# A change to a kernel

A Trainium2 kernel in raw Bass. Each change is traced through the code before it is run; then its result is given, and at the end why.

## The inputs

The reference program's inputs, by name, type and shape:

~~~text
L0_attn_x: float32 [32, 256, 128]
L0_attn_Wq: float32 [128, 128]
L0_attn_bq: float32 [128]
L0_attn_Wk: float32 [128, 128]
L0_attn_bk: float32 [128]
L0_attn_Wv: float32 [128, 128]
L0_attn_bv: float32 [128]
L0_attn_Wo: float32 [128, 128]
L0_attn_bo: float32 [128]
L0_ffn_w_router: float32 [128, 8]
L0_ffn_w1: float32 [8, 128, 256]
L0_ffn_w3: float32 [8, 128, 256]
L0_ffn_w2: float32 [8, 256, 128]
L0_ffn_sw1: float32 [128, 256]
L0_ffn_sw3: float32 [128, 256]
L0_ffn_sw2: float32 [256, 128]
~~~

## The kernel

This version passes the check below. Parts that the changes do not touch are left out, as marked.

~~~python
from contextlib import ExitStack
import concourse.bass as bass
from concourse import mybir
F32 = mybir.dt.float32
F32R = mybir.dt.float32r
BF16 = mybir.dt.bfloat16
U32 = mybir.dt.uint32
ALU = mybir.AluOpType
ACT = mybir.ActivationFunctionType
AX = mybir.AxisListType
P = 128
BANK = 512
NJ = 4
ROWS = P // NJ
EPS = 1e-5
MASKED = -3.0e38
def program(nc, x, wq, bq, wk, bk, wv, bv, wo, bo, w_router, w1, w3, w2, sw1, sw3, sw2, out):
    B, S, D = x.shape
    E, _, HID = w1.shape
    HD = 8
    H = D // HD
    NG = H // NJ
    SEQS = 2
    T = SEQS * S
    NT = T // P
    QT = S // P
    GROUPS = B // SEQS
    NE = E + 1
    NH = HID // P
    STEPS = NE * NH
    PAIRS = NG * SEQS * NJ // 2
    UNITS = SEQS * 3
    SLOTS = 4
    SCALE = float(HD) ** -0.5
    ONE = 3 * HD
    assert D == P and T == BANK and QT == 2 and NH == 2 and GROUPS % 2 == 0 and E == 8
    x_v = x.rearrange("(g s) (t p) d -> g p (s t) d", s=SEQS, p=P)
    out_v = out.rearrange("(g s) (t p) d -> g p (s t) d", s=SEQS, p=P)
    with ExitStack() as ctx:
        def sb(name, shape, dt=F32):
# ... lines 41 to 47 stand in the diff
        wraw = sb("wraw", [P, 4, P])
        wqk = sb("wqk", [P, 2, P])
        wqkhi, wqklo = sb("wqkhi", [P, 2, P], F32R), sb("wqklo", [P, 2, P], F32R)
        wvr = sb("wvr", [P, P + E])
        woT = sb("woT", [P, P])
        bqk = sb("bqk", [P, 2])
        bv_b, bo_b = sb("bv_b", [P, P]), sb("bo_b", [P, P])
        ident, identb = sb("ident", [P, P]), sb("identb", [P, P], BF16)
        causal = sb("causal", [P, 4, P], BF16)
        onerow = sb("onerow", [P, 1])
        iota8 = sb("iota8", [P, E])
        minushalf = sb("minushalf", [P, NT])
        xin = [sb(f"xin{i}", [P, NT, D]) for i in range(2)]
# ... lines 61 to 64 left out
        xT = [sb(f"xT{i}", [P, T]) for i in range(2)]
        xThi = [sb(f"xThi{i}", [P, T], F32R) for i in range(2)]
        xTlo = [sb(f"xTlo{i}", [P, T], F32R) for i in range(2)]
        qkhi = [sb(f"qkhi{i}", [P, T], F32R) for i in range(2)]
        qklo = [sb(f"qklo{i}", [P, T], F32R) for i in range(2)]
        qst = sb("qst", [P, NG, T], F32R)
        qm = sb("qm", [P, NG, T], F32R)
        kbd = sb("kbd", [P, NG, NJ, T], F32R)
        va = [sb(f"va{i}", [P, NT, H, ROWS]) for i in range(2)]
        mx = sb("mx", [P, NG, NT, NJ])
        mcol = sb("mcol", [P, 2, NT, P])
        pt = sb("pt", [P, SLOTS, 2, 3 * P])
        oT = sb("oT", [P, NG, T])
        rec, on = sb("rec", [P, NT, H]), sb("on", [P, NT, D])
# ... lines 79 to 82 left out
        gate1, gate2 = sb("gate1", [P, NT]), sb("gate2", [P, NT])
        hot1, hot2 = sb("hot1", [P, NT, E]), sb("hot2", [P, NT, E])
        cw1, cw2, cw = sb("cw1", [P, NT, E]), sb("cw2", [P, NT, E]), sb("cw", [P, NT, E])
        act1 = [sb(f"act1_{i}", [P, T]) for i in range(2)]
# ... lines 87 to 97 stand in the diff
        waited = sem("waited")
        x_in = [sem(f"x_in{i}") for i in range(2)]
        stored = [sem(f"stored{i}") for i in range(2)]
# ... lines 101 to 107 left out
        xT_copied = sem("xT_copied")
        xT_hi = sem("xT_hi")
        xT_split = sem("xT_split")
        qk_full = sem("qk_full")
        qk_hi = sem("qk_hi")
        qk_split = sem("qk_split")
        qk_stacked = sem("qk_stacked")
# ... lines 115 to 119 left out
        qk_scores = sem("qk_scores")
        max_done = sem("max_done")
# ... lines 122 to 124 left out
        kq_scores = sem("kq_scores")
        exp_done = sem("exp_done")
# ... lines 127 to 129 left out
        oN_full = sem("oN_full")
# ... lines 131 to 134 left out
        h1_full = sem("h1_full")
        h3_full = sem("h3_full")
        silu_done = sem("silu_done")
        hid_done = sem("hid_done")
        y_full = sem("y_full")
        y_added = sem("y_added")
# ... lines 141 to 154 stand in the diff
            return M[USES.index(use) % 2]
        def freed(use, n, group):
            at = USES.index(use)
            before = [k for k in range(at % 2, at, 2) if (group if USES[k] in FINISH else n) is not None]
            if before:
                kind, k = USES[before[-1]]
                base = n if (kind, k) not in FINISH else group
            elif group is None:
                return None
            else:
                kind, k = USES[len(USES) - 2 + at % 2]
                base = group
# ... lines 167 to 169 left out
        def bank_free(pe, use, n, group):
            wait = freed(use, n, group)
            if wait:
                pe.wait_ge(*wait)
# ... lines 174 to 180 left out
        def x_count(n, par):
            return None if n is None else 8 * n + (8 if par else 16)
        block = ctx.enter_context(nc.Block())
        @block.sync
# ... lines 185 to 194 stand in the diff
                    sp.dma_start(bqk[ROWS * j:ROWS * j + ROWS, n:n + 1],
                                 b[ROWS * j:ROWS * j + ROWS].rearrange("(g d) -> d g", d=HD),
# ... lines 197 to 226 stand in the diff
                    sp.dma_start(xin[par][:], x_v[bass.ds(n + 1, 1)].rearrange("o p t d -> (o p) t d"))\
                      .then_inc(x_in[par], 16)
                sp.wait_ge(y_added, 1 + YADDS * (group + 1))
                sp.dma_start(out_v[bass.ds(group, 1)].rearrange("o p t d -> (o p) t d"), res[par][:])\
                  .then_inc(stored[par], 16)
            over_groups(sp, step)
            for s in stored:
# ... lines 234 to 255 stand in the diff
                                        bo_b[:].unsqueeze(1).broadcast_to([P, NT, D]), ALU.add).then_inc(xres_done, 1)
# ... lines 257 to 266 stand in the diff
                diag = pt[:, p % SLOTS, :, 0:2 * P]
                nc.gpsimd.affine_select(out=diag, in_=diag, compare_op=ALU.is_ge, fill=0.0, base=0,
                                        pattern=[[0, 2], [0, 2], [1, P]], channel_multiplier=-1).then_inc(p_masked, 1)
            def step(n, group, par):
# ... lines 271 to 292 stand in the diff
            def hi_of_qk(n):
                for o in range(2):
                    act.wait_ge(qk_full, 2 * n + o + 1)
                    if o == 0 and not (isinstance(n, int) and n == 0):
                        act.wait_ge(qk_stacked, STACKS * n)
                    nc.scalar.activation(qkhi[o][:], bank(("qk", o))[:], ACT.Identity,
# ... lines 299 to 329 stand in the diff
                act.wait_ge(o_full, NG * group + g + 1)
                nc.scalar.activation(oT[:, g, :], Y[g % 2][:], ACT.Copy).then_inc(o_copied, 1)
            over_groups(act, step)
        @block.vector
# ... lines 334 to 361 stand in the diff
                    nc.vector.bn_stats(stats[:, t, :], xin[par][:, t, :]).then_inc(stats_done, 1)
                dve.wait_ge(stats_done, NT * (n + 1))
                dve.sem_inc(waited)
# ... lines 365 to 367 left out
                nc.vector.tensor_scalar(vareps[:], mv[:, :, 1], EPS, None, ALU.add).then_inc(var_done, 1)
            def norm_apply(n, par):
                dve.wait_ge(rstd_done, n + 1)
                for t in range(NT):
                    nc.vector.tensor_scalar(xn[:, t, :], xin[par][:, t, :], mv[:, t, 0:1], rstd[:, t:t + 1],
                                            ALU.subtract, ALU.mult).then_inc(xn_done, 1)
# ... lines 374 to 379 stand in the diff
                                               in1=qkhi[o][:].bitcast(F32), op0=ALU.add, op1=ALU.subtract)\
                  .then_inc(qk_split, 1)
            def copy_v(n, par, k):
                dve.wait_ge(vr_full, 2 * n + k + 1)
                src = bank(("vr", k))[:, 0:2 * (P + E)].rearrange("p (t c) -> p t c", t=2)
                for t in range(2):
                    last = nc.vector.tensor_tensor(va[par][:, 2 * k + t, :, 0:HD],
                                                   src[:, t, 0:P].rearrange("p (h d) -> p h d", d=HD),
                                                   bv_b[:].rearrange("p (h d) -> p h d", d=HD), ALU.add)
                last.then_inc(v_copied, 1)
                nc.vector.tensor_copy(lg[par][:, 2 * k:2 * k + 2, :], src[:, :, P:P + E]).then_inc(lg_copied, 1)
            def route_top(group, par):
                dve.wait_ge(lg_copied, 2 * (group + 1))
                dve.sem_inc(waited)
# ... lines 394 to 402 left out
            def route_gates(group):
# ... lines 404 to 410 left out
                nc.vector.tensor_scalar(gden[:], expgap[:], 1.0, None, ALU.add).then_inc(routed, 1)
# ... lines 412 to 414 left out
                nc.vector.tensor_tensor(cw1[:], hot1[:], gate1[:].unsqueeze(2).broadcast_to([P, NT, E]),
                                        ALU.mult)
                nc.vector.tensor_tensor(gate2[:], expgap[:], gate1[:], ALU.mult).then_inc(routed, 1)
                dve.wait_ge(routed, k + 5)
                nc.vector.tensor_tensor(cw2[:], hot2[:], gate2[:].unsqueeze(2).broadcast_to([P, NT, E]),
# ... lines 420 to 435 stand in the diff
                                        ALU.mult).then_inc(m_split, 1)
                dve.wait_ge(m_split, 2 * (NG * n + g) + 1)
                nc.vector.scalar_tensor_tensor(out=cols[:, :, :, ONE + 1].bitcast(F32R), in0=mx[:, g], scalar=-1.0,
                                               in1=cols[:, :, :, ONE], op0=ALU.mult,
                                               op1=ALU.subtract).then_inc(m_split, 1)
            def add_max(n, g):
# ... lines 442 to 447 stand in the diff
                r = rec[:, t, :].rearrange("p (g j) -> p g j", j=NJ)
                nc.vector.reciprocal(r, src[:, :, :, HD]).then_inc(rec_done, 1)
                dve.wait_ge(rec_done, NT * group + t + 1)
                nc.vector.tensor_tensor(on[:, t, :].rearrange("p (j g d) -> p g j d", g=NG, d=HD), src[:, :, :, 0:HD],
                                        r.unsqueeze(3).broadcast_to([P, NG, NJ, HD]), ALU.mult).then_inc(on_done, 1)
            def hidden(group, s):
                dve.wait_ge(h3_full, STEPS * group + s + 1)
                dve.wait_ge(silu_done, STEPS * group + s + 1)
                nc.vector.tensor_tensor(hid[s // NH % 2][:, s % NH, :], act1[s % 2][:], A[s % 2][:, 1, :],
                                        ALU.mult).then_inc(hid_done, 1)
            def add_expert(group, par, e):
                dve.wait_ge(y_full, NE * group + e + 1)
                if e == 0:
                    dve.wait_ge(xres_done, group + 1)
                if e < E:
                    for t in range(NT):
# ... lines 464 to 466 left out
                        nc.vector.scalar_tensor_tensor(out=acc[:, t, :], in0=Y[e % 2][:, t * D:(t + 1) * D],
                                                       scalar=cw[:, t, e:e + 1], in1=before[:, t, :],
                                                       op0=ALU.mult, op1=ALU.add).then_inc(y_added, 1)
                else:
                    dve.wait_ge(y_added, 1 + YADDS * group + NT * E)
                    dve.wait_ge(stored[par], 16 + 8 * group - (8 if par else 0))
                    nc.vector.tensor_tensor(res[par][:], acc[:], Y[e % 2][:].rearrange("p (t d) -> p t d", d=D),
# ... lines 474 to 524 stand in the diff
            last.then_inc(wT_ready, 1)
            def three(o, hi, lo, xhi, xlo):
                nc.tensor.matmul(o, hi, xhi, start=True, stop=False)
                nc.tensor.matmul(o, hi, xlo, start=False, stop=False)
                return nc.tensor.matmul(o, lo, xhi, start=False, stop=True)
            def transpose_x(n, group):
                bank_free(pe, ("xT", 0), n, group)
                pe.wait_ge(xn_done, NT * (n + 1))
                for t in range(NT):
                    last = nc.tensor.transpose(bank(("xT", 0))[:, t * P:(t + 1) * P], xn[:, t, :], ident[:])
                last.then_inc(xT_full, 1)
            def project_qk(n, group, par):
                pe.wait_ge(xT_split, n + 1)
                for o in range(2):
                    bank_free(pe, ("qk", o), n, group)
# ... lines 540 to 545 stand in the diff
                        last = nc.tensor.matmul(bank(("vr", k))[:, t * (P + E):(t + 1) * (P + E)],
# ... lines 547 to 579 stand in the diff
            def pair_scores(group, p):
                g, b, j0 = of_pair(p)
                if p == 0:
                    pe.wait_ge(hid_done, 1 + STEPS * group)
                if p % 4 == 0:
                    pe.wait_ge(qm_done, NG * group + g + 1)
                if p >= 2:
                    pe.wait_ge(exp_done, PAIRS * group + p - 1)
                for a in range(2):
                    o = A[p % 2][:, a, 0:3 * P].rearrange("p (c q) -> p c q", q=P)
                    for kt, columns in ((1, o[:, 0:2]), (0, o[:, 0:3:2])):
                        last = nc.tensor.matmul(columns, kbd[:, g, j0 + a, b * S + kt * P:b * S + (kt + 1) * P],
                                                qm[:, g, b * S:(b + 1) * S].rearrange("p (c q) -> p c q", q=P),
                                                start=True, stop=True)
                last.then_inc(kq_scores, 1)
            def pair_output(group, par, p):
# ... lines 596 to 599 left out
                if p % 4 == 0 and g >= 2:
                    pe.wait_ge(o_copied, NG * group + g - 1)
                pe.wait_ge(p_masked, PAIRS * group + p + 1)
                for a in range(2):
                    j = j0 + a
                    o = Y[g % 2][ROWS * j:ROWS * (j + 1), b * S:(b + 1) * S]
                    h = NG * j + g
                    pr = pt[:, p % SLOTS, a, :].rearrange("p (c q) -> p c q", q=P)
                    nc.tensor.matmul(o.rearrange("p (c q) -> p c q", q=P), va[par][:, QT * b, h, :], pr[:, 0:3:2],
                                     start=True, stop=False)
                    last = nc.tensor.matmul(o[:, P:2 * P], va[par][:, QT * b + 1, h, :], pr[:, 1],
# ... lines 611 to 628 stand in the diff
                else:
                    pe.wait_ge(y_added, 1 + YADDS * group + NT * (e - 1))
                pe.wait_ge(hid_done, 1 + STEPS * group + NH * (e + 1))
                if e == NE - 1:
                    pe.wait_ge(onT_copied, group + 1)
                for t in range(NT):
                    o, c = Y[e % 2][:, t * D:(t + 1) * D], slice(t * P, (t + 1) * P)
                    for hh in range(NH):
                        last = nc.tensor.matmul(o, hid[e % 2][:, hh, c], w2s[:, e, hh, :], start=(hh == 0),
                                                stop=(hh == NH - 1 and e < NE - 1))
# ... lines 639 to 652 stand in the diff
                for t in range(NT):
                    last = nc.tensor.transpose(bank(("onT", 0))[:, t * P:(t + 1) * P], on[:, t, :], ident[:])
                last.then_inc(onT_full, 1)
# ... lines 656 to 701 stand in the diff
        "L0_attn_bo", "L0_ffn_w_router", "L0_ffn_w1", "L0_ffn_w3", "L0_ffn_w2", "L0_ffn_sw1", "L0_ffn_sw3",
        "L0_ffn_sw2"]
def kernel(**inputs):
# ... lines 705 to 718 left out
~~~

## The check

Each version is built for the chip and then run in the instruction-level simulator with its race detector on. The run must end, and the outputs must be finite and agree with the reference within bounds. A version can fail by a data race, a semaphore race, a deadlock, NaN or inf, wrong values, a read of memory that it has not written, or a refusal by the build. The simulator fills memory that was never written with NaN and refuses most reads of bytes that still belong to an earlier tile.

## Change 1, to the kernel above

~~~diff
--- before.py
+++ after.py
@@ -41,7 +41,6 @@
             return ctx.enter_context(nc.sbuf_tensor(name, shape, dt))
         def sem(name):
             return ctx.enter_context(nc.semaphore(name))
-        w13 = sb("w13", [P, NE, HID])
         w1hi, w1lo = sb("w1hi", [P, NE, HID], F32R), sb("w1lo", [P, NE, HID], F32R)
         w3hi, w3lo = sb("w3hi", [P, NE, HID], F32R), sb("w3lo", [P, NE, HID], F32R)
         w2s = sb("w2s", [P, NE, NH, D])
@@ -87,11 +86,14 @@
         hid = [sb(f"hid{i}", [P, NH, T]) for i in range(2)]
         acc = sb("acc", [P, NT, D])
         res = [sb(f"res{i}", [P, NT, D]) for i in range(2)]
+        w1raw = pt[:].rearrange("p s a c -> p (s a c)")[:, 0:NE * HID].rearrange("p (e h) -> p e h", h=HID)
+        w3raw = w2s[:].rearrange("p e a d -> p e (a d)")
         A = [ctx.enter_context(nc.psum_tensor(f"A{i}", [P, 2, BANK], F32)) for i in range(2)]
         Y = [ctx.enter_context(nc.psum_tensor(f"Y{i}", [P, BANK], F32)) for i in range(2)]
         M = [ctx.enter_context(nc.psum_tensor(f"M{i}", [P, BANK], F32)) for i in range(2)]
         d_watt, d_wexp, d_w2, d_bias = sem("d_watt"), sem("d_wexp"), sem("d_w2"), sem("d_bias")
-        c_pool, c_dve, c_ones = sem("c_pool"), sem("c_dve"), sem("c_ones")
+        c_ident, c_small, c_kzero = sem("c_ident"), sem("c_small"), sem("c_kzero")
+        c_va, c_zero, c_onerow, c_ones = sem("c_va"), sem("c_zero"), sem("c_onerow"), sem("c_ones")
         wT_ready, wT_copied = sem("wT_ready"), sem("wT_copied")
         wqk_hi, wqk_split = sem("wqk_hi"), sem("wqk_split")
         wexp_hi, wexp_split = sem("wexp_hi"), sem("wexp_split")
@@ -141,14 +143,18 @@
         STACKS = 16 * 2 * NJ * 3
         ROUTE = 2 * NT + 9
         YADDS = E * NT + 1
-        FIRST = 3
-        USES = [("xT", 0), ("qk", 0), ("qk", 1), ("vr", 0), ("vr", 1)]
+        PER_SLOT = 2
+        X_AT, V_AT, QK_AT = 2, 4, 7
+        FIRST = 4
+        SLOTS_G = UNITS // PER_SLOT
+        USES = [("xT", 0), ("vr", 0), ("vr", 1), ("qk", 0), ("qk", 1)]
         USES += [("oN", t) for t in range(NT)] + [("onT", 0)]
         FINISH = set(USES[5:])
-        for g in range(NG + 1):
+        for slot in range(NG * SLOTS_G + 1):
+            g, k = divmod(slot, SLOTS_G)
             if g < NG:
-                USES += [("scores", UNITS * g + k) for k in range(UNITS)]
-            if g > 0:
+                USES += [("scores", PER_SLOT * slot + u) for u in range(PER_SLOT)]
+            if g > 0 and k == 0:
                 USES += [("mT", g - 1)]
         assert len(USES) % 2 == 0
         def bank(use):
@@ -185,10 +191,9 @@
         def _(sp):
             for s in stored:
                 sp.sem_inc(s, 16)
+            sp.dma_start(xin[0][:], x_v[0]).then_inc(x_in[0], 16)
             for n, w in enumerate((wq, wk, wv, wo)):
                 sp.dma_start(wraw[:, n, :], w).then_inc(d_watt, 16)
-            sp.dma_start(xin[0][:], x_v[0]).then_inc(x_in[0], 16)
-            sp.dma_start(xin[1][:], x_v[1]).then_inc(x_in[1], 16)
             sp.dma_start(wvr[:, P:P + E], w_router).then_inc(d_watt, 16)
             for n, b in enumerate((bq, bk)):
                 for j in range(NJ):
@@ -197,30 +202,41 @@
                                  allow_slow_non_contiguous=True).then_inc(d_bias, 16)
             for b, t in ((bv, bv_b), (bo, bo_b)):
                 sp.dma_start(t[:], b.partition_broadcast(P)).then_inc(d_bias, 16)
-            sp.dma_start(w13[:, 0:E, :], w1.rearrange("e d h -> d e h")).then_inc(d_wexp, 16)
-            sp.dma_start(w13[:, E, :], sw1).then_inc(d_wexp, 16)
-            for e in range(E):
-                sp.dma_start(w2s[:, e], w2[e].rearrange("(a p) d -> p a d", p=P)).then_inc(d_w2, 16)
-            sp.dma_start(w2s[:, E], sw2.rearrange("(a p) d -> p a d", p=P)).then_inc(d_w2, 16)
-            def stack(n):
-                for o, (dst, parts) in enumerate(((qst, (qkhi, qkhi, qklo)), (kbd, (qkhi, qklo, qkhi)))):
-                    sp.wait_ge(qk_split, 2 * n + o + 1)
-                    for j in range(NJ):
-                        for r in range(3):
-                            at = ROWS * j + HD * r
-                            to = dst[at:at + HD] if o == 0 else dst[at:at + HD, :, j, :]
-                            sp.dma_start(to.bitcast(F32), parts[r][o][ROWS * j:ROWS * j + ROWS, :].bitcast(F32)).then_inc(qk_stacked, 16)
+            for raw, w, sw in ((w1raw, w1, sw1), (w3raw, w3, sw3)):
+                sp.dma_start(raw[:, 0:E, :], w.rearrange("e d h -> d e h")).then_inc(d_wexp, 16)
+                sp.dma_start(raw[:, E, :], sw).then_inc(d_wexp, 16)
+            sp.dma_start(xin[1][:], x_v[1]).then_inc(x_in[1], 16)
+            def stack(o, dst, parts):
+                for j in range(NJ):
+                    for r in range(3):
+                        at = ROWS * j + HD * r
+                        to = dst[at:at + HD] if o == 0 else dst[at:at + HD, :, j, :]
+                        sp.dma_start(to.bitcast(F32), parts[r][o][ROWS * j:ROWS * j + ROWS, :].bitcast(F32))\
+                          .then_inc(qk_stacked, 16)
+            def stack_q(n):
+                sp.wait_ge(qk_split, 2 * n + 1)
+                stack(0, qst, (qkhi, qkhi, qklo))
+            def stack_k(n, group):
+                sp.wait_ge(qk_split, 2 * n + 2)
+                sp.sem_inc(waited)
+                if group is None:
+                    sp.wait_ge(c_ones, NJ)
+                else:
+                    sp.wait_ge(kq_scores, PAIRS * (group + 1))
+                stack(1, kbd, (qkhi, qklo, qkhi))
             def step(n, group, par):
                 if group is None:
-                    sp.wait_ge(c_ones, NJ)
-                    stack(n)
-                    sp.wait_ge(wexp_split, 1)
-                    sp.dma_start(w13[:, 0:E, :], w3.rearrange("e d h -> d e h")).then_inc(d_wexp, 16)
-                    sp.dma_start(w13[:, E, :], sw3).then_inc(d_wexp, 16)
+                    sp.wait_ge(c_zero, 1)
+                    stack_q(n)
+                    stack_k(n, group)
+                    sp.wait_ge(wexp_split, 2)
+                    for e in range(E):
+                        sp.dma_start(w2s[:, e], w2[e].rearrange("(a p) d -> p a d", p=P)).then_inc(d_w2, 16)
+                    sp.dma_start(w2s[:, E], sw2.rearrange("(a p) d -> p a d", p=P)).then_inc(d_w2, 16)
                     return
                 if n is not None:
-                    sp.wait_ge(kq_scores, PAIRS * (group + 1))
-                    stack(n)
+                    stack_q(n)
+                    stack_k(n, group)
                 if n is not None and not (isinstance(n, int) and n == GROUPS - 1):
                     sp.wait_ge(xn_done, NT * (group + 1))
                     sp.wait_ge(xres_done, group + 1)
@@ -234,22 +250,20 @@
                 sp.wait_ge(s, 16 + 16 * GROUPS // 2)
         @block.gpsimd
         def _(pool):
-            nc.gpsimd.memset(ident[:], 0.0).then_inc(c_pool, 1)
-            nc.gpsimd.memset(identb[:], 0.0).then_inc(c_pool, 1)
-            nc.gpsimd.memset(causal[:], 0.0).then_inc(c_pool, 1)
-            pool.wait_ge(c_pool, 3)
-            for m in (ident, identb):
-                nc.gpsimd.affine_select(out=m[:], in_=m[:], compare_op=ALU.not_equal, fill=1.0, base=0,
-                                        pattern=[[-1, P]], channel_multiplier=1).then_inc(c_pool, 1)
+            nc.gpsimd.memset(ident[:], 0.0).then_inc(c_ident, 1)
+            nc.gpsimd.memset(identb[:], 0.0).then_inc(c_small, 1)
+            nc.gpsimd.memset(causal[:], 0.0).then_inc(c_small, 1)
+            pool.wait_ge(c_ident, 1)
+            nc.gpsimd.affine_select(out=ident[:], in_=ident[:], compare_op=ALU.not_equal, fill=1.0, base=0,
+                                    pattern=[[-1, P]], channel_multiplier=1).then_inc(c_ident, 1)
+            nc.gpsimd.memset(minushalf[:], -0.5).then_inc(c_small, 1)
+            pool.wait_ge(c_small, 3)
+            nc.gpsimd.affine_select(out=identb[:], in_=identb[:], compare_op=ALU.not_equal, fill=1.0, base=0,
+                                    pattern=[[-1, P]], channel_multiplier=1).then_inc(c_small, 1)
             nc.gpsimd.affine_select(out=causal[:], in_=causal[:], compare_op=ALU.is_ge, fill=MASKED, base=0,
-                                    pattern=[[0, 4], [-1, P]], channel_multiplier=1).then_inc(c_pool, 1)
+                                    pattern=[[0, 4], [-1, P]], channel_multiplier=1).then_inc(c_small, 1)
             nc.gpsimd.iota(iota8[:], pattern=[[1, E]], base=0, channel_multiplier=0,
-                           allow_small_or_imprecise_dtypes=True).then_inc(c_pool, 1)
-            nc.gpsimd.memset(minushalf[:], -0.5).then_inc(c_pool, 1)
-            nc.gpsimd.memset(qst[:].bitcast(F32), 0.0).then_inc(c_pool, 1)
-            nc.gpsimd.memset(kbd[:].bitcast(F32), 0.0).then_inc(c_pool, 1)
-            nc.gpsimd.memset(mcol[:], 0.0).then_inc(c_pool, 1)
-            pool.wait_ge(d_bias, 16 * (2 * NJ + 2))
+                           allow_small_or_imprecise_dtypes=True).then_inc(c_small, 1)
             def xres_of(n, par, count):
                 pool.wait_ge(x_in[par], count)
                 nc.gpsimd.tensor_tensor(xres[par][:], xin[par][:],
@@ -257,10 +271,6 @@
             def inverse_deviation(n):
                 pool.wait_ge(var_done, n + 1)
                 nc.gpsimd.tensor_tensor(rstd[:], vareps[:], minushalf[:], ALU.pow).then_inc(rstd_done, 1)
-            def split_x(n, par):
-                pool.wait_ge(xT_hi, n + 1)
-                nc.gpsimd.tensor_tensor(xTlo[par][:], xT[par][:], xThi[par][:].bitcast(F32),
-                                        ALU.subtract).then_inc(xT_split, 1)
             def mask(group, p):
                 pool.wait_ge(exp_done, PAIRS * group + p + 1)
                 pool.sem_inc(waited)
@@ -271,22 +281,19 @@
                 count = x_count(n, 1 - par)
                 if group is None:
                     inverse_deviation(n)
+                    nc.gpsimd.memset(kbd[:].bitcast(F32), 0.0).then_inc(c_kzero, 1)
+                    pool.wait_ge(d_bias, 16 * (2 * NJ + 2))
                     xres_of(n, 1 - par, count)
-                    split_x(n, 1 - par)
                     return
                 for p in range(PAIRS):
                     if p == 0 and n is not None:
                         inverse_deviation(n)
                     mask(group, p)
-                    if p == 5 and n is not None:
-                        xres_of(n, 1 - par, count)
-                    if p == 6 and n is not None:
-                        split_x(n, 1 - par)
+                if n is not None:
+                    xres_of(n, 1 - par, count)
             over_groups(pool, step)
         @block.scalar
         def _(act):
-            act.wait_ge(wT_copied, 2)
-            nc.scalar.activation(wqkhi[:], wqk[:], ACT.Copy).then_inc(wqk_hi, 1)
             def split_x(n, par):
                 act.wait_ge(xT_copied, n + 1)
                 nc.scalar.activation(xThi[par][:], bank(("xT", 0))[:], ACT.Copy).then_inc(xT_hi, 1)
@@ -299,31 +306,34 @@
                                          bias=bqk[:, o:o + 1]).then_inc(qk_hi, 1)
             def step(n, group, par):
                 if group is None:
+                    act.wait_ge(wT_copied, 2)
+                    nc.scalar.activation(wqkhi[:], wqk[:], ACT.Copy).then_inc(wqk_hi, 1)
+                    split_x(n, 1 - par)
                     act.wait_ge(d_bias, 16 * (2 * NJ + 2))
-                    split_x(n, 1 - par)
                     hi_of_qk(n)
-                    for k, hi in enumerate((w1hi, w3hi)):
+                    for k, (hi, raw) in enumerate(((w1hi, w1raw), (w3hi, w3raw))):
                         act.wait_ge(d_wexp, 32 * (k + 1))
-                        nc.scalar.activation(hi[:], w13[:], ACT.Copy).then_inc(wexp_hi, 1)
+                        nc.scalar.activation(hi[:], raw, ACT.Copy).then_inc(wexp_hi, 1)
                     return
                 for p in range(PAIRS):
                     act.wait_ge(kq_scores, PAIRS * group + p + 1)
                     nc.scalar.activation(pt[:, p % SLOTS], A[p % 2][:, :, 0:3 * P], ACT.Exp, scale=SCALE)\
                       .then_inc(exp_done, 1)
-                    if p == 2:
+                    if p == 1:
                         act.wait_ge(routed, ROUTE * group + 2 * NT + 2)
                         nc.scalar.activation(expgap[:], gap[:], ACT.Exp).then_inc(gap_exp, 1)
-                    if p == 5 and n is not None:
+                    if p == X_AT and n is not None:
                         split_x(n, 1 - par)
-                    if p == 9 and n is not None:
+                    if p == QK_AT + 1 and n is not None:
                         hi_of_qk(n)
                     if p % 4 == 2 and p > 4:
                         copy_o(act, group, p // 4 - 1)
-                copy_o(act, group, NG - 1)
                 for s in range(STEPS):
                     act.wait_ge(h1_full, STEPS * group + s + 1)
                     nc.scalar.activation(act1[s % 2][:], A[s % 2][:, 0, :], ACT.Silu).then_inc(silu_done, 1)
-                    if s == 3:
+                    if s == 0:
+                        copy_o(act, group, NG - 1)
+                    if s == 2:
                         act.wait_ge(onT_full, group + 1)
                         nc.scalar.activation(onT[:], bank(("onT", 0))[:], ACT.Copy).then_inc(onT_copied, 1)
             def copy_o(act, group, g):
@@ -334,28 +344,32 @@
         def _(dve):
             dve.sem_inc(hid_done)
             dve.sem_inc(y_added)
-            for i in range(2):
-                nc.vector.memset(va[i][:], 0.0).then_inc(c_dve, 1)
-            dve.wait_ge(c_dve, 2)
-            for i in range(2):
-                nc.vector.memset(va[i][:, :, :, HD:HD + 1], 1.0).then_inc(c_dve, 1)
-            dve.wait_ge(c_pool, 11)
-            nc.vector.tensor_reduce(onerow[:], ident[:].rearrange("p (j r) -> p j r", r=ROWS)[:, :, ONE:ONE + 2],
-                                    AX.XY, ALU.add).then_inc(c_dve, 1)
-            dve.wait_ge(wT_ready, 1)
-            for o in range(2):
-                nc.vector.tensor_copy(wqk[:, o, :].rearrange("p (j d g) -> p j g d", j=NJ, d=HD),
-                                      A[0][:, 0, o * P:(o + 1) * P].rearrange("p (j g d) -> p j g d", j=NJ, d=HD))\
-                  .then_inc(wT_copied, 1)
-            nc.vector.tensor_copy(wvr[:, 0:P], A[0][:, 0, 2 * P:3 * P]).then_inc(wT_copied, 1)
-            nc.vector.tensor_copy(woT[:], A[0][:, 0, 3 * P:4 * P]).then_inc(wT_copied, 1)
-            dve.wait_ge(wqk_hi, 1)
-            nc.vector.tensor_tensor(wqklo[:], wqk[:], wqkhi[:].bitcast(F32), ALU.subtract).then_inc(wqk_split, 1)
-            dve.wait_ge(c_dve, 5)
-            for j in range(NJ):
-                rows = slice(ROWS * j, ROWS * (j + 1))
-                nc.vector.tensor_scalar(kbd[rows, :, j, :], kbd[rows, :, j, :].bitcast(F32), onerow[rows, 0:1], None,
-                                        ALU.add).then_inc(c_ones, 1)
+            def attention_weights():
+                dve.wait_ge(wT_ready, 1)
+                for o in range(2):
+                    nc.vector.tensor_copy(wqk[:, o, :].rearrange("p (j d g) -> p j g d", j=NJ, d=HD),
+                                          A[0][:, 0, o * P:(o + 1) * P].rearrange("p (j g d) -> p j g d", j=NJ, d=HD))\
+                      .then_inc(wT_copied, 1)
+                nc.vector.tensor_copy(wvr[:, 0:P], A[0][:, 0, 2 * P:3 * P]).then_inc(wT_copied, 1)
+                nc.vector.tensor_copy(woT[:], A[0][:, 0, 3 * P:4 * P]).then_inc(wT_copied, 1)
+                dve.wait_ge(wqk_hi, 1)
+                nc.vector.tensor_tensor(wqklo[:], wqk[:], wqkhi[:].bitcast(F32), ALU.subtract).then_inc(wqk_split, 1)
+            def value_padding():
+                for i in range(2):
+                    nc.vector.memset(va[i][:], 0.0).then_inc(c_va, 1)
+                dve.wait_ge(c_va, 2)
+                for i in range(2):
+                    nc.vector.memset(va[i][:, :, :, HD:HD + 1], 1.0).then_inc(c_va, 1)
+            def ones_of_k():
+                dve.wait_ge(c_ident, 2)
+                nc.vector.tensor_reduce(onerow[:], ident[:].rearrange("p (j r) -> p j r", r=ROWS)[:, :, ONE:ONE + 2],
+                                        AX.XY, ALU.add).then_inc(c_onerow, 1)
+                dve.wait_ge(c_onerow, 1)
+                dve.wait_ge(c_kzero, 1)
+                for j in range(NJ):
+                    rows = slice(ROWS * j, ROWS * (j + 1))
+                    nc.vector.tensor_scalar(kbd[rows, :, j, :], kbd[rows, :, j, :].bitcast(F32), onerow[rows, 0:1],
+                                            None, ALU.add).then_inc(c_ones, 1)
             def norm_stats(n, par, count):
                 dve.wait_ge(x_in[par], count)
                 for t in range(NT):
@@ -374,6 +388,10 @@
             def copy_x(n, par):
                 dve.wait_ge(xT_full, n + 1)
                 nc.vector.tensor_copy(xT[par][:], bank(("xT", 0))[:]).then_inc(xT_copied, 1)
+            def lo_of_x(n, par):
+                dve.wait_ge(xT_hi, n + 1)
+                nc.vector.tensor_tensor(xTlo[par][:], xT[par][:], xThi[par][:].bitcast(F32),
+                                        ALU.subtract).then_inc(xT_split, 1)
             def lo_of_qk(n, o):
                 dve.wait_ge(qk_hi, 2 * n + o + 1)
                 nc.vector.scalar_tensor_tensor(out=qklo[o][:], in0=bank(("qk", o))[:], scalar=bqk[:, o:o + 1],
@@ -420,16 +438,17 @@
                                         ALU.mult).then_inc(routed, 1)
                 dve.wait_ge(routed, k + 6)
                 nc.vector.tensor_tensor(cw[:], cw1[:], cw2[:], ALU.add).then_inc(routed, 1)
-            def maxima(n, g):
-                for k in range(UNITS):
-                    b, u = divmod(k, 3)
-                    src = bank(("scores", UNITS * g + k))
-                    dve.wait_ge(qk_scores, UNITS * (NG * n + g) + k + 1)
-                    if u == 0:
-                        o, i = mx[:, g, QT * b, :], src[:].rearrange("p (j k) -> p j k", j=NJ)
-                    else:
-                        o, i = mx[:, g, QT * b + 1, 2 * u - 2:2 * u], src[:].rearrange("p (j k) -> p j k", j=2)
-                    nc.vector.reduce_max(o, i, AX.X).then_inc(max_done, 1)
+            def row_maxima(n, k):
+                b, u = divmod(k % UNITS, 3)
+                g = k // UNITS
+                src = bank(("scores", k))
+                dve.wait_ge(qk_scores, UNITS * NG * n + k + 1)
+                if u == 0:
+                    o, i = mx[:, g, QT * b, :], src[:].rearrange("p (j k) -> p j k", j=NJ)
+                else:
+                    o, i = mx[:, g, QT * b + 1, 2 * u - 2:2 * u], src[:].rearrange("p (j k) -> p j k", j=2)
+                nc.vector.reduce_max(o, i, AX.X).then_inc(max_done, 1)
+            def split_max(n, g):
                 cols = mcol[:, g % 2].rearrange("p t (j r) -> p t j r", r=ROWS)
                 dve.wait_ge(max_done, UNITS * (NG * n + g + 1))
                 nc.vector.tensor_scalar(cols[:, :, :, ONE].bitcast(F32R), mx[:, g], -1.0, None,
@@ -442,6 +461,15 @@
                 dve.wait_ge(mT_full, NG * n + g + 1)
                 nc.vector.tensor_tensor(qm[:, g, :], qst[:, g, :].bitcast(F32), bank(("mT", g))[:],
                                         ALU.add).then_inc(qm_done, 1)
+            def maxima(n, slot):
+                g, k = divmod(slot, SLOTS_G)
+                if g < NG:
+                    for u in range(PER_SLOT):
+                        row_maxima(n, PER_SLOT * slot + u)
+                    if k == SLOTS_G - 1:
+                        split_max(n, g)
+                if g > 0 and k == 0:
+                    add_max(n, g - 1)
             def normalise(group, t):
                 src = bank(("oN", t))[:].rearrange("p (g j r) -> p g j r", g=NG, r=ROWS)
                 dve.wait_ge(oN_full, NT * group + t + 1)
@@ -474,51 +502,54 @@
                                             ALU.add).then_inc(y_added, 1)
             def step(n, group, par):
                 count = x_count(n, 1 - par)
+                if group is None:
+                    value_padding()
                 if n is not None:
                     norm_stats(n, 1 - par, count)
-                if group is not None:
+                if group is None:
+                    for z in (qst[:].bitcast(F32), mcol[:]):
+                        nc.vector.memset(z, 0.0).then_inc(c_zero, 1)
+                else:
                     route_top(group, par)
                 if n is not None:
                     norm_apply(n, 1 - par)
-                if group is not None:
+                if group is None:
+                    attention_weights()
+                else:
                     route_gates(group)
                 if n is not None:
+                    copy_x(n, 1 - par)
+                    lo_of_x(n, 1 - par)
                     if group is None:
                         dve.wait_ge(d_bias, 16 * (2 * NJ + 2))
-                    copy_x(n, 1 - par)
+                    copy_v(n, 1 - par, 0)
+                    copy_v(n, 1 - par, 1)
                     lo_of_qk(n, 0)
                     lo_of_qk(n, 1)
-                    copy_v(n, 1 - par, 0)
-                    copy_v(n, 1 - par, 1)
-                if group is None:
-                    for g in range(NG):
-                        maxima(n, g)
-                        if g > 0:
-                            add_max(n, g - 1)
-                    add_max(n, NG - 1)
-                    for k, (hi, lo) in enumerate(((w1hi, w1lo), (w3hi, w3lo))):
+                if group is None:
+                    ones_of_k()
+                    for k, (lo, raw, hi) in enumerate(((w1lo, w1raw, w1hi), (w3lo, w3raw, w3hi))):
                         dve.wait_ge(wexp_hi, k + 1)
-                        nc.vector.tensor_tensor(lo[:], w13[:], hi[:].bitcast(F32), ALU.subtract).then_inc(wexp_split, 1)
+                        nc.vector.tensor_tensor(lo[:], raw, hi[:].bitcast(F32), ALU.subtract).then_inc(wexp_split, 1)
+                    for slot in range(NG * SLOTS_G + 1):
+                        maxima(n, slot)
                     return
                 for e in range(NE):
-                    hidden(group, NH * e)
-                    hidden(group, NH * e + 1)
+                    for hh in range(NH):
+                        s = NH * e + hh
+                        hidden(group, s)
+                        if e == 0:
+                            for t in range(hh * NT // NH, (hh + 1) * NT // NH):
+                                normalise(group, t)
+                        if n is not None and 0 <= s - FIRST <= NG * SLOTS_G:
+                            maxima(n, s - FIRST)
                     if e > 0:
                         add_expert(group, par, e - 1)
-                    if e == 0:
-                        for t in range(NT):
-                            normalise(group, t)
-                    if n is not None and FIRST <= e <= FIRST + NG:
-                        g = e - FIRST
-                        if g < NG:
-                            maxima(n, g)
-                        if g > 0:
-                            add_max(n, g - 1)
                 add_expert(group, par, NE - 1)
             over_groups(dve, step)
         @block.tensor
         def _(pe):
-            pe.wait_ge(c_pool, 11)
+            pe.wait_ge(c_ident, 2)
             pe.wait_ge(d_watt, 16 * 5)
             for k in range(4):
                 last = nc.tensor.transpose(A[0][:, 0, k * P:(k + 1) * P], wraw[:, k, :], ident[:])
@@ -540,6 +571,7 @@
                     three(bank(("qk", o))[:], wqkhi[:, o, :], wqklo[:, o, :], xThi[par][:], xTlo[par][:])\
                         .then_inc(qk_full, 1)
             def project_v(n, group, par):
+                pe.wait_ge(xT_copied, n + 1)
                 for k in range(2):
                     bank_free(pe, ("vr", k), n, group)
                     for t in range(2):
@@ -547,33 +579,39 @@
                                                 xT[par][:, (2 * k + t) * P:(2 * k + t + 1) * P], wvr[:],
                                                 start=True, stop=True)
                     last.then_inc(vr_full, 1)
-            def scores(n, group, g):
-                if g == 0:
+            def scores(n, group, k):
+                g = k // UNITS
+                b, u = divmod(k % UNITS, 3)
+                if k == 0:
                     pe.wait_ge(qk_stacked, STACKS * (n + 1))
-                for k in range(UNITS):
-                    b, u = divmod(k, 3)
-                    use = ("scores", UNITS * g + k)
-                    o = bank(use)
-                    bank_free(pe, use, n, group)
-                    at = b * S + (P if u else 0)
-                    q = qst[:, g, at:at + P]
-                    if u == 0:
-                        nc.tensor.matmul(o[:].rearrange("p (j k) -> p j k", j=NJ), q, kbd[:, g, :, at:at + P],
-                                         start=True, stop=False)
-                        last = nc.tensor.matmul(o[:].rearrange("p (j k) -> p j k", j=NJ), identb[:], causal[:],
-                                                start=False, stop=True)
-                    else:
-                        nc.tensor.matmul(o[:].rearrange("p (j k) -> p j k", j=2), q,
-                                         kbd[:, g, 2 * u - 2:2 * u, b * S:(b + 1) * S], start=True, stop=False)
-                        last = nc.tensor.matmul(o[:].rearrange("p (j k) -> p j k", j=2)[:, :, P:2 * P], identb[:],
-                                                causal[:, 0:2, :], start=False, stop=True)
-                    last.then_inc(qk_scores, 1)
+                o = bank(("scores", k))
+                bank_free(pe, ("scores", k), n, group)
+                at = b * S + (P if u else 0)
+                q = qst[:, g, at:at + P]
+                if u == 0:
+                    nc.tensor.matmul(o[:].rearrange("p (j k) -> p j k", j=NJ), q, kbd[:, g, :, at:at + P],
+                                     start=True, stop=False)
+                    last = nc.tensor.matmul(o[:].rearrange("p (j k) -> p j k", j=NJ), identb[:], causal[:],
+                                            start=False, stop=True)
+                else:
+                    nc.tensor.matmul(o[:].rearrange("p (j k) -> p j k", j=2), q,
+                                     kbd[:, g, 2 * u - 2:2 * u, b * S:(b + 1) * S], start=True, stop=False)
+                    last = nc.tensor.matmul(o[:].rearrange("p (j k) -> p j k", j=2)[:, :, P:2 * P], identb[:],
+                                            causal[:, 0:2, :], start=False, stop=True)
+                last.then_inc(qk_scores, 1)
             def transpose_max(n, group, g):
                 bank_free(pe, ("mT", g), n, group)
                 pe.wait_ge(m_split, 2 * (NG * n + g + 1))
                 for t in range(NT):
                     last = nc.tensor.transpose(bank(("mT", g))[:, t * P:(t + 1) * P], mcol[:, g % 2, t, :], ident[:])
                 last.then_inc(mT_full, 1)
+            def prepare_maxima(n, group, slot):
+                g, k = divmod(slot, SLOTS_G)
+                if g < NG:
+                    for u in range(PER_SLOT):
+                        scores(n, group, PER_SLOT * slot + u)
+                if g > 0 and k == 0:
+                    transpose_max(n, group, g - 1)
             def of_pair(p):
                 g, r = divmod(p, SEQS * 2)
                 return g, r // 2, (r % 2) * 2
@@ -611,18 +649,17 @@
                                             start=False, stop=True)
                 if p % 4 == 3:
                     last.then_inc(o_full, 1)
-            def up(group, par, e):
-                for hh in range(NH):
-                    s = NH * e + hh
-                    if s < 2:
-                        pe.wait_ge(exp_done, PAIRS * (group + 1) - 1 + s)
-                    else:
-                        pe.wait_ge(hid_done, STEPS * group + s)
-                    c = slice(hh * P, (hh + 1) * P)
-                    three(A[s % 2][:, 0, :], w1hi[:, e, c], w1lo[:, e, c], xThi[par][:], xTlo[par][:])\
-                        .then_inc(h1_full, 1)
-                    three(A[s % 2][:, 1, :], w3hi[:, e, c], w3lo[:, e, c], xThi[par][:], xTlo[par][:])\
-                        .then_inc(h3_full, 1)
+            def up(group, par, s):
+                e, hh = divmod(s, NH)
+                if s < 2:
+                    pe.wait_ge(exp_done, PAIRS * (group + 1) - 1 + s)
+                else:
+                    pe.wait_ge(hid_done, STEPS * group + s)
+                c = slice(hh * P, (hh + 1) * P)
+                three(A[s % 2][:, 0, :], w1hi[:, e, c], w1lo[:, e, c], xThi[par][:], xTlo[par][:])\
+                    .then_inc(h1_full, 1)
+                three(A[s % 2][:, 1, :], w3hi[:, e, c], w3lo[:, e, c], xThi[par][:], xTlo[par][:])\
+                    .then_inc(h3_full, 1)
             def down(group, e):
                 if e < 2:
                     pe.wait_ge(o_copied, NG * (group + 1) - 1 + e)
@@ -639,14 +676,14 @@
                     if e == NE - 1:
                         last = nc.tensor.matmul(o, onT[:, c], woT[:], start=False, stop=True)
                 last.then_inc(y_full, 1)
-            def attention_rows(n, group):
-                for t in range(NT):
-                    bank_free(pe, ("oN", t), n, group)
+            def attention_rows(n, group, t):
+                bank_free(pe, ("oN", t), n, group)
+                if t == 0:
                     pe.wait_ge(o_copied, NG * (group + 1))
-                    for g in range(NG):
-                        last = nc.tensor.transpose(bank(("oN", t))[:, g * P:(g + 1) * P], oT[:, g, t * P:(t + 1) * P],
-                                                   ident[:])
-                    last.then_inc(oN_full, 1)
+                for g in range(NG):
+                    last = nc.tensor.transpose(bank(("oN", t))[:, g * P:(g + 1) * P], oT[:, g, t * P:(t + 1) * P],
+                                               ident[:])
+                last.then_inc(oN_full, 1)
             def attention_columns(n, group):
                 bank_free(pe, ("onT", 0), n, group)
                 pe.wait_ge(on_done, NT * (group + 1))
@@ -656,46 +693,48 @@
             def step(n, group, par):
                 if group is None:
                     transpose_x(n, group)
+                    pe.wait_ge(wT_copied, 4)
+                    project_v(n, group, 1 - par)
                     pe.wait_ge(wqk_split, 1)
                     project_qk(n, group, 1 - par)
-                    pe.wait_ge(wT_copied, 4)
-                    project_v(n, group, 1 - par)
-                    for g in range(NG):
-                        scores(n, group, g)
-                        if g > 0:
-                            transpose_max(n, group, g - 1)
-                    transpose_max(n, group, NG - 1)
+                    pe.wait_ge(c_small, 6)
+                    for slot in range(NG * SLOTS_G + 1):
+                        if slot == SLOTS_G:
+                            pe.wait_ge(c_zero, 2)
+                        prepare_maxima(n, group, slot)
                     pe.wait_ge(wexp_split, 2)
                     pe.wait_ge(d_w2, 16 * NE)
-                    pe.wait_ge(c_dve, 4)
+                    pe.wait_ge(c_va, 4)
                     return
                 lag = 3
                 for p in range(PAIRS + lag):
                     if p < PAIRS:
                         pair_scores(group, p)
                     if n is not None:
-                        if p == 4:
+                        if p == X_AT:
                             transpose_x(n, group)
-                        if p == 8:
+                        if p == V_AT:
+                            project_v(n, group, 1 - par)
+                        if p == QK_AT:
                             project_qk(n, group, 1 - par)
-                        if p == 10:
-                            project_v(n, group, 1 - par)
+                    if p == PAIRS + lag - 2:
+                        up(group, par, 0)
                     if p >= lag:
                         pair_output(group, par, p - lag)
                 for e in range(NE):
-                    up(group, par, e)
+                    for hh in range(NH):
+                        s = NH * e + hh
+                        if s > 0:
+                            up(group, par, s)
+                        if e == 0:
+                            for t in range(hh * NT // NH, (hh + 1) * NT // NH):
+                                attention_rows(n, group, t)
+                        if s == 2:
+                            attention_columns(n, group)
+                        if n is not None and 0 <= s - FIRST <= NG * SLOTS_G:
+                            prepare_maxima(n, group, s - FIRST)
                     if e > 0:
                         down(group, e - 1)
-                    if e == 0:
-                        attention_rows(n, group)
-                    if e == 1:
-                        attention_columns(n, group)
-                    if n is not None and FIRST <= e <= FIRST + NG:
-                        g = e - FIRST
-                        if g < NG:
-                            scores(n, group, g)
-                        if g > 0:
-                            transpose_max(n, group, g - 1)
                 down(group, NE - 1)
             over_groups(pe, step)
 _INS = ["L0_attn_x", "L0_attn_Wq", "L0_attn_bq", "L0_attn_Wk", "L0_attn_bk", "L0_attn_Wv", "L0_attn_bv", "L0_attn_Wo",
~~~

### Trace

1. Inventory, in the diff's order.
 - Buffers: `w13` is removed. `w1raw` becomes a view of `pt` and `w3raw` a view of `w2s`.
 - Semaphores: `c_pool` and `c_dve` split into `c_ident`, `c_small`, `c_kzero`, `c_va`, `c_zero`, `c_onerow`, `c_ones`.
 - `USES`: vr goes before qk; scores are cut into 2-unit slots; `FIRST` is 4.
 - SP: xin[0] loads first; w1 and w3 loads are issued together on `d_wexp`; `stack` splits into q and k; w2 waits for `wexp_split` 2.
 - Pool: constants regrouped, `split_x` leaves, `xres_of` moves after the masks.
 - ACT: startup order, raw views, new trip numbers.
 - DVE: startup functions, qst/mcol memsets, `lo_of_x`, `maxima` by slot.
 - PE: slots, `up` by step, `attention_rows` by t, new waits.

2. Views. `pt` holds 4*2*384 = 3072 elements per partition; `w1raw` takes 9*256 = 2304. `w2s` is [P, 9, 2, 128], so `w3raw` is 9 x 256 exactly. Both are contiguous, so the rearranges are legal. Space falls, since `w13` goes.

3. Does anything overwrite the raw weights early? The first Exp into `pt` waits for `kq_scores`, which PE raises only after `pe.wait_ge(wexp_split, 2)`. The w2 loads wait on `sp.wait_ge(wexp_split, 2)`. DVE raises that count after both subtractions, and each subtraction waited for `wexp_hi`, so ACT's reads precede too. WAR is closed on both buffers.

4. Are the raw weights present when first read? SP issues, with no wait between them, `raw[:, 0:E, :]` and `raw[:, E, :]` for w1, then the same pair for w3. All four carry `.then_inc(d_wexp, 16)`, so the final value is 64. ACT reads `w1raw` after `act.wait_ge(d_wexp, 32 * (k + 1))` with k = 0, that is 32.

5. Can 32 be reached without both w1 loads? The two shared-weight loads (E row of each) are small: 256 floats per partition against 2048. Partial engine increments from all four can sum to 32. The Trainium skill's DMA page says that completion is not FIFO per issuing engine, and that two in-flight DMAs sharing a semaphore can pass a threshold meant for the earlier one. Issue order on SP therefore gives no order of increments.

6. Was this so before? The removed lines `sp.wait_ge(wexp_split, 1)` before the w3 loads made the first 32 belong to w1 alone: `wexp_split` 1 needs `wexp_hi` 1, which needs `d_wexp` 32. That wait left together with `w13`. No other line holds the w3 loads back, and ACT has no other wait that implies w1 landed. `d_bias` covers only earlier bias transfers. The suspicion stands: the wait for 32 can be met by different sets of increments.

7. Other shared DMA counts. `d_watt` is awaited at 80, all five. `d_bias` is awaited at 160, all of 2*4 + 2 transfers. `d_w2` is awaited at 144, all nine. `qk_stacked` is awaited at multiples of STACKS = 16*2*4*3 = 384, always whole rounds; `stack_q` of the next round starts only after `qk_split`, downstream of ACT's own wait for the previous total. Only `d_wexp` 32 is a partial total with later increments already in flight.

8. Constants. `c_small`: memsets of identb, causal and minushalf make 3, two selects and iota make 6, matching PE's 6. `c_ident` makes 2. Pool's wait for 3 comes after all three memsets, with no later increment issued yet, so it is unambiguous. `c_zero`: qst then mcol, both on DVE, whose queue is strict FIFO; SP's wait for 1 means qst, and PE's wait for 2 precedes the first `transpose_max`.

9. kbd. Pool zeroes it (`c_kzero`), DVE adds the ones after that wait, SP's `stack_k` waits `c_ones` 4. On DVE `ones_of_k` follows `lo_of_qk`, which depends on no stack, so startup does not cycle. In later rounds kbd is refilled only after `kq_scores` PAIRS*(group+1).

10. qst in steady state no longer waits for `kq_scores`. Its readers are `scores` and `add_max`. `qk_split` of round n is raised by DVE after the previous `add_max`, which waited for `mT_full`, behind the scores on PE. Pair scores read `qm` instead. The order holds.

11. Banks. NG = 4, SLOTS_G = 3, `USES` has 10 + 24 + 4 = 38 entries, even. xT M0, vr0 M1, vr1 M0, qk0 M1, qk1 M0, oN0 M1, through onT M1, then score0 M0. In slot 3 score6 is on M0, score7 on M1, mT0 on M0 after score6; DVE runs the two maxima, then `add_max`, the same order as PE. The table behind `freed` is left out.

12. Deadlock trips. At p = 2 PE needs `xn_done`, which DVE raises before `route_gates`. ACT's p = 2 split needs `xT_copied`, after `gap_exp` raised at p = 1. At p = 4 vr1 needs xT freed, done at ACT's p = 2. At p = 7 qk needs `lo_of_x`; ACT takes qk at p = 8. `up(…, 0)` at p = 17 waits for exp 15 of 16, freeing A[0]. ACT then runs silu 0 and `copy_o` 3, which `attention_rows` awaits. The last slot is s = 16 of 18. No cycle appears.

13. `xres_of` after the masks: DVE's last read of that buffer was in group-1, before the `hid_done` that PE awaited at p = 0. Ordered.

14. Weighing. The one fault is the wait for 32 on `d_wexp` with 64 counts in flight, met during startup before any group. Its consequence would be a read of `w1raw` before w1 has landed, but the ambiguous wait itself comes first and exists on every schedule. The forecast is a semaphore race at ACT's first `d_wexp` wait; a pass would need the four same-queue transfers to count as ordered, which the DMA rules deny.

Verdict before the run: it fails with a semaphore race (chance of passing: 10 in 100).

### Result

The version failed with a semaphore race.

~~~text
SemaphoreRace: Activation (I-604) waits for semaphore $101 d_wexp >= 32, which can be met by SP (I-70) (incremented it to 16), SP (I-71) (incremented it to 32) and also by SP (I-72) (incremented it to 48), SP (I-73) (incremented it to 64): on hardware the wait may pass after either.
~~~

## Trying a fix

Steps 4 to 6 already found this fault: Activation I-604 is ACT's first wait, `d_wexp` >= 32. SP I-70 and I-71 are the w1 loads, I-72 and I-73 the w3 loads. A repair needs a count that only w1 can raise, so each weight gets its own semaphore.

~~~diff
--- before.py
+++ after.py
@@ -92,5 +92,6 @@
         Y = [ctx.enter_context(nc.psum_tensor(f"Y{i}", [P, BANK], F32)) for i in range(2)]
         M = [ctx.enter_context(nc.psum_tensor(f"M{i}", [P, BANK], F32)) for i in range(2)]
-        d_watt, d_wexp, d_w2, d_bias = sem("d_watt"), sem("d_wexp"), sem("d_w2"), sem("d_bias")
+        d_watt, d_w2, d_bias = sem("d_watt"), sem("d_w2"), sem("d_bias")
+        d_wexp = [sem(f"d_wexp{i}") for i in range(2)]
         c_ident, c_small, c_kzero = sem("c_ident"), sem("c_small"), sem("c_kzero")
         c_va, c_zero, c_onerow, c_ones = sem("c_va"), sem("c_zero"), sem("c_onerow"), sem("c_ones")
@@ -203,7 +204,7 @@
             for b, t in ((bv, bv_b), (bo, bo_b)):
                 sp.dma_start(t[:], b.partition_broadcast(P)).then_inc(d_bias, 16)
-            for raw, w, sw in ((w1raw, w1, sw1), (w3raw, w3, sw3)):
-                sp.dma_start(raw[:, 0:E, :], w.rearrange("e d h -> d e h")).then_inc(d_wexp, 16)
-                sp.dma_start(raw[:, E, :], sw).then_inc(d_wexp, 16)
+            for k, (raw, w, sw) in enumerate(((w1raw, w1, sw1), (w3raw, w3, sw3))):
+                sp.dma_start(raw[:, 0:E, :], w.rearrange("e d h -> d e h")).then_inc(d_wexp[k], 16)
+                sp.dma_start(raw[:, E, :], sw).then_inc(d_wexp[k], 16)
             sp.dma_start(xin[1][:], x_v[1]).then_inc(x_in[1], 16)
             def stack(o, dst, parts):
@@ -313,5 +314,5 @@
                     hi_of_qk(n)
                     for k, (hi, raw) in enumerate(((w1hi, w1raw), (w3hi, w3raw))):
-                        act.wait_ge(d_wexp, 32 * (k + 1))
+                        act.wait_ge(d_wexp[k], 32)
                         nc.scalar.activation(hi[:], raw, ACT.Copy).then_inc(wexp_hi, 1)
                     return
~~~

Each semaphore now receives two increments of 16, and ACT waits for the full 32, so no other transfer can stand in for a w1 load. DVE's reads stay behind `wexp_hi`. One more semaphore is taken and no buffer space. The early overlap of both loads is kept. The remaining risk is a fault that the first one hid, in the bank table that is left out or in the new order of slots; the printed waits look consistent. Chance of passing: 83 in 100.

The patched version passed the check.

The pass confirms that the wait for 32 on the shared `d_wexp` was the fault reported and that no fault the check can find was hidden behind it; the patched version was not run on a chip. The patch cures the fault, keeps all four loads in flight together and gives up only one more semaphore. "ACT's first wait" is false as worded: ACT waits first for `wT_copied`, and the wait meant is its first on `d_wexp`. A repair also does not strictly need a count that only w1 can raise: a wait for all 64 before the first read would close the race too, but ACT would then wait for w3 before it reads w1.

## Why change 1 failed

The rule comes from the Trainium skill's DMA page: completion is not FIFO per issuing engine, and in-flight DMAs that share a semaphore can fill each other's count. Before the change, `sp.wait_ge(wexp_split, 1)` held the w3 loads until w1 was consumed. By that page a chip could be harmed too: ACT could read `w1raw` before w1 has landed.

The trace in hindsight. Step 5 decided it, and step 6 names the removed wait that had kept w3 back. One slip does not bear on the fault: step 1 lists `c_ones` among the semaphores that `c_pool` and `c_dve` split into, though the code before the change already declares it. The counts hold: 64 on `d_wexp`, 384 for STACKS, 38 entries in `USES`, and 15 of 16 exps before `up`. Steps 11 to 13 rest partly on left-out lines: what frees each bank, what `route_gates` waits for and where `xres` is read. The pass of the patched version shows that these and the other shared counts in step 7 do not trip the checker.

To carry over. When DMAs can be in flight together on one semaphore, check every wait that counts only some of them. An increment that the wait does not count must be ordered after the wait or after the increments that it counts. Where it is not, give each awaited group its own semaphore, hold the later DMAs back with a wait, or wait for the full total.
